# The Scalar engine's per-tile completion marker in the hand-synchronised subject-conditioned residual matmul

A Trainium2 kernel in Tile, reviewed for correctness before it was run.

## The reference

~~~python
import numpy as np
import jax
import jax.numpy as jnp
def _softmax(x, axis=-1):
    return jax.nn.softmax(x, axis=axis)
def _gelu(x):
    return jax.nn.gelu(x, approximate=True)
def _silu(x):
    return jax.nn.silu(x)
def _sigmoid(x):
    return jax.nn.sigmoid(x)
def _layernorm(x, axis=-1, eps=1e-05):
    m = jnp.mean(x, axis=axis, keepdims=True)
    v = jnp.var(x, axis=axis, keepdims=True)
    return (x - m) / jnp.sqrt(v + eps)
def _scatter_add(tgt, idx, src, axis=0):
    return tgt.at[idx].add(src)
def _segment_sum(src, seg, n):
    return jax.ops.segment_sum(src, seg, n)
kernel_name = 'mk_cond_resid_d1_seqx_r2_f87d8e'
def setup_inputs(seed: int=0):
    np.random.seed(seed)
    _w = jnp.asarray
    def _rec_inputs():
        import jax
        import jax.numpy as jnp
        _rk = jax.random.key(seed)
        x = -7.109e-05 + 0.9999 * jax.random.normal(jax.random.fold_in(_rk, 1), (128, 128, 1024), jnp.float32)
        _lenS = 128 - jax.random.randint(jax.random.fold_in(_rk, 7), (128,), 0, max(1, 128 // 4) + 1, jnp.int32)
        _lenS2 = 128 - jax.random.randint(jax.random.fold_in(_rk, 8), (128,), 0, max(1, 128 // 4) + 1, jnp.int32)
        itok_B_0_7 = jax.random.randint(jax.random.fold_in(_rk, 11), (128,), 0, 8, jnp.int32)
        return (x, itok_B_0_7)
    x, itok_B_0_7 = _rec_inputs()
    def _L0_cond_setup():
        import jax, jax.numpy as jnp
        import numpy as np
        B, C, D, T, N_SUBJECTS = (128, 128, 128, 1024, 8)
        key = jax.random.key(seed)
        kx, ks, kw = jax.random.split(key, 3)
        x = jax.random.normal(kx, (B, C, T), dtype=jnp.float32)
        subjects = jax.random.randint(ks, (B,), 0, N_SUBJECTS, dtype=jnp.int64)
        weights = jax.random.normal(kw, (N_SUBJECTS, C, D), dtype=jnp.float32) * (1.0 / C ** 0.5)
        return {'x': x, 'subjects': subjects, 'weights': weights}
    _L0_cond_all = _L0_cond_setup()
    _L0_cond_in = {k: v for k, v in _L0_cond_all.items() if k in ('weights',)}
    del _L0_cond_all
    return {'x': x, 'itok_B_0_7': itok_B_0_7, 'L0_cond_weights': _L0_cond_in['weights']}
def reference(x, itok_B_0_7, L0_cond_weights):
    import jax
    import jax.numpy as jnp
    def _L0_cond_ref(x, subjects, weights):
        import jax, jax.numpy as jnp
        import numpy as np
        B, C, D, T, N_SUBJECTS = (128, 128, 128, 1024, 8)
        w = weights[subjects]
        out = jnp.einsum('bct,bcd->bdt', x, w)
        return out
    x = x + _L0_cond_ref(x, itok_B_0_7, L0_cond_weights)
    return x
_drawn_inputs = setup_inputs
def setup_inputs(seed=0):
    import zlib
    import numpy as np
    out = dict(_drawn_inputs(seed))
    spreads = {}
    factors = {}
    for name, (base, spread) in spreads.items():
        noise = np.random.default_rng([zlib.crc32(name.encode()), seed]).standard_normal(out[name].shape)
        drawn = base * np.exp(spread * noise) if base else spread * noise
        out[name] = jnp.asarray(drawn.astype(out[name].dtype))
    for name, factor in factors.items():
        out[name] = (out[name] * factor).astype(out[name].dtype)
    return out
~~~

## The kernel before

This version read memory that it had not written, or went out of bounds:

~~~text
RuntimeError: Attempt to read data for sbuf tensor mark (id: 7) accessed memory that's uninitialized
~~~

~~~python
from contextlib import ExitStack
import concourse.bass as bass
import concourse.tile as tile
from concourse import mybir
from concourse._compat import with_exitstack
F32 = mybir.dt.float32
I32 = mybir.dt.int32
ALU = mybir.AluOpType
H = 2
P = 2
R = 2
N = 512
IN = 4
OUT = 8
PAIR = 2
WHOLE = 12
DMA = 16
IDLE = 6
ROWS = 8
ALIGN = 4096
QUEUES = {mybir.EngineType.SP: "qSPDynamicHW", mybir.EngineType.Activation: "qActDynamicHW"}
def transfer(nc, engine, out, in_):
    later, nc._always_lower_symbolic_ap = nc._always_lower_symbolic_ap, False
    ins, outs = engine.lower_ap_dma(in_), engine.lower_ap_dma(out)
    nc._always_lower_symbolic_ap = later
    return engine.add_instruction(
        mybir.InstDMACopy(
            name=nc.get_next_instruction_name(),
            engine=engine.engine,
            ins=ins,
            outs=outs,
            mode="Copy",
            cce_op=ALU.bypass,
            queue=QUEUES[engine.engine],
        )
    )
@with_exitstack
def kernel_body(
    ctx: ExitStack,
    tc: tile.TileContext,
    x: bass.AP,
    subjects: bass.AP,
    weights: bass.AP,
    out: bass.AP,
):
    nc = tc.nc
    B, C, T = x.shape
    S, _, D = weights.shape
    A = C // R
    Q = P * H
    NT = B // Q
    SIZE = R * T
    BANKS = SIZE // N
    def sbuf(name, *shape, dtype=F32):
        return ctx.enter_context(nc.sbuf_tensor(name, list(shape), dtype)).ap()
    same = sbuf("same", C, 1, R * D)
    mark = sbuf("mark", 1, 1)
    index = sbuf("index", 1, B + 2 * Q, dtype=I32)
    ws = [[sbuf(f"w{u}{p}", C, 1, R * D) for p in range(P)] for u in range(1)]
    room = -(nc.sbuf_base + -nc.sbuf_base % 32) % ALIGN
    if room:
        sbuf("room", C, room // 4)
    x_in = sbuf("x_in", C, IN * P * SIZE)
    x_out = sbuf("x_out", C, OUT * P * SIZE)
    w_all = sbuf("w_all", C, S, R * D)
    ws += [[sbuf(f"w{u}{p}", C, 1, R * D) for p in range(P)] for u in range(1, 2)]
    w_raw = x_out[:, (OUT * P - 1) * SIZE : (OUT * P - 1) * SIZE + S * D]
    pick = x_out[:, (OUT * P - 1) * SIZE + S * D :].rearrange("c (r p) -> c r p", p=C)[:, :R]
    zeros = x_out[:, (OUT * P - 2) * SIZE : (OUT * P - 2) * SIZE + N]
    given, near, wrap = (
        x_out[:1, (OUT * P - 3) * SIZE + k * B : (OUT * P - 3) * SIZE + (k + 1) * B].bitcast(I32)
        for k in range(3)
    )
    ps = [
        ctx.enter_context(nc.psum_tensor(f"ps{p}", [C, BANKS, N], F32)).ap() for p in range(P)
    ]
    s_given = tc.alloc_semaphore("s_given")
    s_wall = tc.alloc_semaphore("s_wall")
    s_index = tc.alloc_semaphore("s_index")
    s_zeros = tc.alloc_semaphore("s_zeros")
    s_same = tc.alloc_semaphore("s_same")
    s_pick = tc.alloc_semaphore("s_pick")
    s_picked = tc.alloc_semaphore("s_picked")
    s_sort = tc.alloc_semaphore("s_sort")
    s_ready = tc.alloc_semaphore("s_ready")
    s_go = tc.alloc_semaphore("s_go")
    s_eaten = tc.alloc_semaphore("s_eaten")
    s_product, s_added, s_free, s_room = (
        [tc.alloc_semaphore(f"s_{name}{p}") for p in range(P)]
        for name in ("product", "added", "free", "room")
    )
    s_in = [tc.alloc_semaphore(f"s_in{k}") for k in range(IN)]
    s_out = [tc.alloc_semaphore(f"s_out{k}") for k in range(OUT)]
    stores = [(i, 1) for i in range(NT - WHOLE)]
    stores += [(i, PAIR) for i in range(NT - WHOLE, NT, PAIR)]
    stored, counts = {}, [0] * OUT
    for i, n in stores:
        counts[i % OUT] += DMA
        stored[i] = (n, counts[i % OUT])
    def load(k, p, turn=None):
        at = (k % IN * P + p) * SIZE
        first = k * Q + p * H
        if turn is not None:
            first = turn * (IN * Q) + first
        transfer(
            nc,
            nc.scalar,
            x_in[:, at : at + SIZE],
            x[bass.ds(first, H)].rearrange("h (b r) t -> (h b) (r t)", r=ROWS),
        ).then_inc(s_in[k % IN], DMA)
    def store(i, n):
        at = i % OUT * P * SIZE
        return transfer(
            nc,
            nc.sync,
            out[i * Q : (i + n) * Q].rearrange("(g h) (a r) t -> (h a) g (r t)", h=H, r=R),
            x_out[:, at : at + n * P * SIZE].rearrange("a (o f) -> a o f", o=1),
        )
    def subjects_of(at):
        _, subject = nc.values_load_multi_w_load_instructions(
            index[0:1, at],
            engines=[mybir.EngineType.DVE],
            min_val=0,
            max_val=S - 1,
            skip_runtime_bounds_check_because="the index is clamped on the chip above",
        )
        return subject
    def place(u, subject):
        return [
            nc.vector.tensor_tensor(
                ws[u][p][h * A : (h + 1) * A],
                w_all[h * A : (h + 1) * A, bass.ds(subject[p * H + h], 1), :],
                same[h * A : (h + 1) * A],
                ALU.add,
            )
            for p in range(P)
            for h in range(H)
        ]
    def multiply(i):
        nc.tensor.wait_ge(s_go, 1).then_inc(s_go, -1)
        nc.tensor.wait_ge(s_ready, 1).then_inc(s_ready, -1)
        for b in range(BANKS):
            if b < BANKS // 2:
                for p in range(P):
                    nc.tensor.wait_ge(s_free[p], 1 + p).then_inc(s_free[p], -1 - p)
            for r in range(R):
                for p in reversed(range(P)):
                    for h in range(H):
                        bank = b * 2 % BANKS + (b * 2 // BANKS + h) % 2
                        e, t = divmod(bank * N, T)
                        rows = slice(h * A, (h + 1) * A)
                        cols = slice((h ^ p) * A, ((h ^ p) + 1) * A)
                        at = (i % IN * P + p) * SIZE + r * T + t
                        mm = nc.tensor.matmul(
                            ps[p][cols, bank],
                            ws[i % 2][p][rows, 0, r * D + e * A : r * D + (e + 1) * A],
                            x_in[rows, at : at + N],
                            start=r == 0,
                            stop=r == R - 1,
                        )
                        if r == R - 1 and b >= BANKS // 2:
                            mm.then_inc(s_product[p], 1)
    def half_of(slot, half):
        at = slot * (P * SIZE) + half * T
        banks = slice(half * (T // N), (half + 1) * (T // N))
        return at, banks
    def copy(slot, half):
        at, banks = half_of(slot, half)
        return nc.vector.tensor_copy(
            x_out[:, bass.ds(at, T)], ps[0][:, banks].rearrange("d b n -> d (b n)")
        )
    def swap(slot, half, h):
        at, banks = half_of(slot, half)
        return nc.scalar.copy(
            x_out[h * A : (h + 1) * A, bass.ds(at + SIZE, T)],
            ps[1][(1 - h) * A : (2 - h) * A, banks].rearrange("d b n -> d (b n)"),
        )
    def sort(engine, r):
        engine(
            w_all.rearrange("c s (r e a) -> c r s e a", r=R, e=R)[:, r],
            ps[0][:, r * R : (r + 1) * R].rearrange("c g (s a e) -> c (g s) e a", a=A, e=R),
        ).then_inc(s_sort, 1)
    def take(i):
        slot = i % OUT if isinstance(i, int) else i
        nc.scalar.wait_ge(s_room[1], 1).then_inc(s_room[1], -1)
        for half in range(2):
            nc.scalar.wait_ge(s_product[1], H).then_inc(s_product[1], -H)
            for h in range(H):
                swap(slot, half, h).then_inc(s_free[1], 1)
        nc.scalar.copy(mark, mark).then_inc(s_added[1], 1)
    with tc.tile_critical():
        load(0, 0)
        transfer(
            nc,
            nc.scalar,
            w_raw.rearrange("c (s d) -> c s d", s=S),
            weights.rearrange("s c d -> c s d"),
        ).then_inc(s_wall, DMA)
        nc.sync.dma_start(given, subjects.rearrange("(o b) -> o b", o=1)).then_inc(s_given, DMA)
        nc.vector.memset(zeros, 0.0).then_inc(s_zeros, 1)
        nc.tensor.wait_ge(s_zeros, 1)
        for _ in range(IDLE):
            nc.tensor.matmul(ps[P - 1][:, BANKS - 1], zeros[:, :D], zeros, start=True, stop=True)
        nc.vector.memset(index[:, B:], 0).then_inc(s_index, 1)
        nc.gpsimd.wait_ge(s_zeros, 1)
        nc.gpsimd.affine_select(
            pick.rearrange("c r (h b) -> c r h b", h=H),
            zeros[:, : R * C].rearrange("c (r h b) -> c r h b", r=R, h=H),
            [[-1, R], [0, H], [-R, A]],
            ALU.not_equal,
            1.0,
            base=0,
            channel_multiplier=1,
        ).then_inc(s_pick, 1)
        for h in range(H):
            if h:
                nc.gpsimd.wait_ge(s_same, h)
            nc.gpsimd.affine_select(
                same[:, 0, :],
                same[:, 0, :] if h else zeros[:, : R * D],
                [[2 * C, R], [-2 * C, R], [-1, A]],
                ALU.not_equal,
                1.0,
                base=-h * A,
                channel_multiplier=1,
            ).then_inc(s_same, 1)
        for p in range(P):
            nc.gpsimd.wait_ge(s_same, H).then_inc(s_room[p], OUT)
        for k in range(IN):
            for p in range(P):
                if (k, p) != (0, 0):
                    load(k, p)
        nc.tensor.wait_ge(s_pick, 1)
        nc.tensor.wait_ge(s_wall, DMA)
        for r in range(R):
            for g in range(S * D // N):
                nc.tensor.matmul(
                    ps[0][:, r * R + g],
                    pick[:, r],
                    w_raw[:, g * N : (g + 1) * N],
                    start=True,
                    stop=True,
                ).then_inc(s_picked, 1)
        nc.scalar.wait_ge(s_picked, S * D // N * R)
        sort(nc.scalar.copy, 1)
        with nc.scalar.Fori(0, NT // IN - 1) as turn:
            for k in range(IN):
                take((turn * IN + k) % OUT)
                nc.scalar.wait_ge(s_eaten, 1).then_inc(s_eaten, -1)
                for p in range(P):
                    load(IN + k, p, turn)
        for i in range(NT - IN, NT):
            take(i)
        nc.vector.wait_ge(s_given, DMA)
        nc.vector.tensor_scalar(near, given, -S, S - 1, ALU.max, ALU.min).then_inc(s_index, 1)
        nc.vector.wait_ge(s_index, 2)
        nc.vector.tensor_scalar(wrap, near, 0, S, ALU.is_lt, ALU.mult).then_inc(s_index, 1)
        nc.vector.wait_ge(s_index, 3)
        nc.vector.tensor_tensor(index[:, :B], near, wrap, ALU.add).then_inc(s_index, 1)
        for i in range(NT):
            if i - OUT in stored:
                n, count = stored[i - OUT]
                for p in range(P):
                    nc.gpsimd.wait_ge(s_out[i % OUT], count).then_inc(s_room[p], n)
            nc.gpsimd.wait_ge(s_in[i % IN], DMA * P * (i // IN + 1)).then_inc(s_ready, 1)
        for i, n in stores[:-1]:
            for p in range(P):
                nc.sync.wait_ge(s_added[p], i + n)
            store(i, n).then_inc(s_out[i % OUT], DMA)
        nc.vector.wait_ge(s_index, 4)
        subject = subjects_of(slice(0, 2 * Q))
        nc.vector.wait_ge(s_picked, S * D // N * R)
        sort(nc.vector.tensor_copy, 0)
        nc.vector.wait_ge(s_sort, R)
        nc.vector.wait_ge(s_same, H)
        for u in range(2):
            placed = place(u, subject[u * Q : (u + 1) * Q])
            placed[0].then_inc(s_free[0], 1)
            placed[1].then_inc(s_free[1], 2)
            placed[-1].then_inc(s_go, 1)
        with nc.vector.Fori(0, NT // 2) as turn:
            for u in range(2):
                subject = subjects_of(bass.ds(turn * (2 * Q) + (u + 2) * Q, Q))
                slot = (turn * 2 + u) % OUT
                nc.vector.wait_ge(s_room[0], 1).then_inc(s_room[0], -1)
                for half in range(2):
                    nc.vector.wait_ge(s_product[0], H).then_inc(s_product[0], -H)
                    copied = copy(slot, half).then_inc(s_free[0], 1)
                placed = place(u, subject)
                placed[0].then_inc(s_added[0], 1)
                placed[1].then_inc(s_eaten, 1)
                placed[-1].then_inc(s_go, 1)
        with nc.tensor.Fori(0, NT // IN):
            for i in range(IN):
                multiply(i)
    with tc.tile_critical() as waits:
        for i, n in stores[:-1]:
            if i >= NT - OUT:
                nc.scalar.wait_ge(s_out[i % OUT], stored[i][1])
    last = store(*stores[-1])
    tc.add_manual_dep(
        last.ins,
        waits.name,
        mybir.DependencyInfo(mybir.DependencyClass.NoSync, mybir.DependencyReason.SCHED_ONLY),
        reason="the end of the program waits for it",
    )
_INS = ["x", "itok_B_0_7", "L0_cond_weights"]
_OUTS = [((128, 128, 1024), "float32")]
def kernel(**inputs):
    import numpy as _np
    import concourse.bacc as _bacc
    import concourse.tile as _tile
    from concourse import mybir as _mybir
    from concourse.bass_utils import run_bass_kernel_spmd as _run
    nc = _bacc.Bacc("TRN2", target_bir_lowering=False, num_devices=1)
    arrays, args = {}, []
    for name in _INS:
        a = _np.ascontiguousarray(inputs[name])
        arrays[f"in_{name}_dram"] = a
        args.append(nc.dram_tensor(f"in_{name}_dram", a.shape, _mybir.dt.from_np(a.dtype), kind="ExternalInput").ap())
    for i, (shape, dtype) in enumerate(_OUTS):
        dt = _mybir.dt.from_np(_np.dtype(dtype))
        args.append(nc.dram_tensor(f"out_{i}_dram", shape, dt, kind="ExternalOutput").ap())
    with _tile.TileContext(nc) as tc:
        kernel_body(tc, *args)
    r = _run(nc, [arrays], core_ids=[0])
    return r.results[0]["out_0_dram"]
~~~

## The change

The kernel computes `x + W[subject]ᵀx` by adding an identity to each selected weight matrix, so one fp32 matmul also carries the residual. Loads, matmuls, PSUM evacuation and stores run as a ring of tiles under hand-written semaphores. After the Scalar engine's four `swap` copies of a tile, a one-element copy into `mark` raises `s_added[1]`, which tells the store queue that this half of the tile is in `x_out`. The revision takes that element from `same`, a constant tile already filled during setup.

~~~diff
--- before.py
+++ after.py
@@ -186,9 +186,9 @@
         for half in range(2):
             nc.scalar.wait_ge(s_product[1], H).then_inc(s_product[1], -H)
             for h in range(H):
                 swap(slot, half, h).then_inc(s_free[1], 1)
-        nc.scalar.copy(mark, mark).then_inc(s_added[1], 1)
+        nc.scalar.copy(mark, same[:1, 0, :1]).then_inc(s_added[1], 1)
     with tc.tile_critical():
         load(0, 0)
         transfer(
             nc,
~~~

## The check

The check is the build for the chip, then a run in the instruction-level simulator with its race detector on. The run must end, and the outputs must be finite and agree with the reference within bounds. The ways it can end:

A. it passes
B. a data race: two accesses to the same memory (SBUF, PSUM or DRAM) that nothing orders, a PSUM bank conflict among them
C. a semaphore race: a wait that different increments can meet, or an increment or clear that is not ordered with a wait and can change what the wait sees
D. deadlock or hang: instructions wait on each other for ever, whether the build finds the cycle, the simulator stops, or the run times out
E. NaN or inf turns up in an output or on the way
F. wrong values: finite, but they differ from the reference by more than the check allows
G. a read of memory that was never written or still holds another tile's data, or an access out of bounds
H. the build refuses the kernel: no space, an operand or instruction that the hardware rules do not allow, or a check of the builder such as low-precision accumulation
I. the chip stops the program with an error

## The review, before the run

**The changed line.** `nc.scalar.copy(mark, same[:1, 0, :1])` has [1,1] on both sides, fp32, partition 0. `same` is written by two Pool `affine_select` calls, each raising `s_same`, and together they cover all 128×256 elements. Pool then runs `wait_ge(s_same, H).then_inc(s_room[p], OUT)`, and `take` starts with `wait_ge(s_room[1], 1)`. The first marker therefore follows both writes. A second chain gives the same order: DVE waits `s_same`, then `s_go`, PE, `s_product[1]`, ACT. Nothing writes `same` later, and DVE's `place` only reads it. The uninitialised read is gone.

**`mark` itself.** It is now written 32 times and never read. Successive writes come from one in-order engine with no semaphore between them. This is a write after write, with no remaining read after write. This is the place that deserves the least trust, since it depends on how strictly the detector treats one engine's writes. PE's six warm-up matmuls into one bank have the same shape.

**What the marker certifies.** SP waits `s_added[p] >= i + n` and reads what the swaps wrote. This relies on in-order completion on ACT, as `placed[0]` does for DVE's copies. Totals are 32 on each `s_added`.

**PSUM.** Per tile PE takes 2 from `s_free[0]` and 4 from `s_free[1]`.
- The two initial `place` calls supply 2 and 4.
- Each later tile gives 2 from `copy` and 4 from `swap`.
- ACT can raise `s_free[1]` only after `b=2` of tile 0, when both DVE tokens have been consumed, so the two producers cannot be confused.
- `b=0` and `b=2` fill banks 0 and 1 over both partition halves; `b=1` and `b=3` fill banks 2 and 3. Each of the last two steps adds 2 to each `s_product`, matching the two waits for `H`.
- PE writes one half while the reader holds the other. `start` on `r == 0` clears only its own bank and partition half.

**Weights and `x_in`.** PE issues p=1 before p=0, so the last `s_product[0]` covers all matmuls of the tile. DVE then overwrites `ws[u]` and raises `s_eaten`; ACT reloads the slot after that. `s_go` gives 34 and 32 are used; `s_eaten` gives 32 and 28 are used. `s_in` is waited at 32 per turn, which needs both loads. The last load starts at sample 126.

**`x_out` room.** Pool gives 8 + 20×1 + 2×2 = 32 tokens, one per take. At i=28 it waits for `store(20,2)`, whose takes are already released, so there is no cycle. Paired stores use slots 4–5, 6–7, 0–1 and so on, never wrapping. Setup scratch in slots 6 and 7 has been consumed before tiles 6 and 7 overwrite it, through the `s_go` and `s_product` chains.

**End.** The second critical waits for stores 24, 26 and 28 at 64 each. Earlier stores are awaited by Pool. The final store carries no explicit `s_added` wait and relies on Tile's dependency on the critical section; the edit leaves that structure alone.

**Layout and numerics.**
- `x_in[h*64+b, r*1024+t]` is `x[h, 2b+r, t]`.
- `pick` and `sort` give `w[s, 2b+r, 2a+e]`.
- `same` is 1 exactly when a=b and r=e.
- The p=1 column swap is undone by `swap`. The store's `(h a)` merge is legal because 64×2048 = 131072.
- The index is clamped and wrapped to 0..7, and the last look-ahead reads `index[132:136]`, which is zeroed.
- All arithmetic on `x` and the weights is fp32.

**Space and operands.** About 206 KiB per partition, close to the roughly 208 KiB that the Trainium skill's SBUF page gives as usable. The allocation is unchanged from a version that reached simulation.

Chances: A 0.77, B 0.10, C 0.04, D 0.03, E 0.01, F 0.02, G 0.02, H 0.01, I 0.00

Forecast: A

## The result

The version failed with a data race.

~~~text
RaceCondition: Single-core race (core 0)
WRITE(mark) without proper synchronization with prior op WRITE(mark) which is Activation instruction #15, but this WRITE is only synchronized with Activation instructions through #14.
Prior Instruction I-109 : ACT TensorCopy out=[dt.float32@mark_set:[[1, 1], [1, 1]]] in=[dt.float32@same_set:[[256, 1], [1, 1]]]  update:S[s_added1]++1
Current Instruction I-134 : ACT TensorCopy out=[dt.float32@mark_set:[[1, 1], [1, 1]]] in=[dt.float32@same_set:[[256, 1], [1, 1]]]  update:S[s_added1]++1
~~~

## The repair

A later version passed the same check. Against the failing version:

~~~diff
--- before.py
+++ after.py
@@ -54,7 +54,7 @@
     def sbuf(name, *shape, dtype=F32):
         return ctx.enter_context(nc.sbuf_tensor(name, list(shape), dtype)).ap()
     same = sbuf("same", C, 1, R * D)
-    mark = sbuf("mark", 1, 1)
+    mark = sbuf("mark", 1, OUT)
     index = sbuf("index", 1, B + 2 * Q, dtype=I32)
     ws = [[sbuf(f"w{u}{p}", C, 1, R * D) for p in range(P)] for u in range(1)]
     room = -(nc.sbuf_base + -nc.sbuf_base % 32) % ALIGN
@@ -187,7 +187,7 @@
             nc.scalar.wait_ge(s_product[1], H).then_inc(s_product[1], -H)
             for h in range(H):
                 swap(slot, half, h).then_inc(s_free[1], 1)
-        nc.scalar.copy(mark, same[:1, 0, :1]).then_inc(s_added[1], 1)
+        nc.scalar.copy(mark[:, bass.ds(slot, 1)], same[:1, 0, :1]).then_inc(s_added[1], 1)
     with tc.tile_critical():
         load(0, 0)
         transfer(
~~~

## Which parts matter

Each of these was run through the same check:

- only the part of the repair at lines 57 to 57 (from `mark = sbuf("mark", 1, 1)`) of the failing version: was refused by the build ("AssertionError: tensor_copy free size mismatch: AP[0] has 8 elements per partition, AP[1] has 1 elements per partition /   line 325, in kernel: kernel_body(tc, *args) /   line 248, in kernel_body: take((turn * IN + k) % OUT)")
- only the part of the repair at lines 190 to 190 (from `nc.scalar.copy(mark, same[:1, 0, :1]).then_inc(s_added[1], 1)`) of the failing version: was refused by the build ("IndexError: For AP AP { tensor: Py(0x7f37282a1800), offset: Int(0), ap: BoxedI64Pairs([[1, 1], [1, 1]]), const_val: None, runtime_checks: RuntimeChecks(None), dep_tracking_offset: None }, index DynSlice(start=RuntimeValue(val=BinaryOp(left=RuntimeValue(val=BinaryOp(left=RuntimeValue(val=RegisterHandles(handles=(RegisterHandle(name="Activation_Activation_tile_subject_residual_kernel_fori_97_i_snap_100", engine=Activation),)), min_val=0, max_val=6, guaranteed_mod_val=0, out_of_modulus=1), right=RuntimeValue(val=4, min_val=4, max_val=4, guaranteed_mod_val=0")

## Why

**The fault.** `nc.scalar.copy(mark, same[:1, 0, :1]).then_inc(s_added[1], 1)` runs once per tile, and `mark = sbuf("mark", 1, 1)` holds a single element. Every marker therefore writes the same four bytes. Nothing that the Scalar engine has waited on by the next marker proves that the previous one has finished.

**Which instructions.** Count the Scalar engine's work without its waits and register steps, starting at 1. `load(0, 0)` and the weight transfer are 2, and the other seven loads bring it to 9. `sort(nc.scalar.copy, 1)` is 10, the four swaps of the first `take` are 11 to 14, and its marker is 15. This tally fits the message's "#15" and "through #14". On it, the prior write is the marker of tile 0 and the current write is the marker of tile 1.

**Why through #14.** Each tile on PE takes 2 from `s_free[1]` at `b=0` and 2 more at `b=1`. The two initial `place` calls supply 4, which tile 0 uses. Tile 1 must use the four increments of tile 0's swaps.

PE raises `s_product[1]` only at `b=2` and `b=3`, after both waits. When `take` of tile 1 passes `nc.scalar.wait_ge(s_product[1], H)`, it has heard that all four swaps of tile 0 ended, which is instruction 14. The marker raises only `s_added[1]`, and only SP waits on that.

The news comes back to the Scalar engine by a longer path: SP's store, `s_out`, Pool, then `s_room[1]`. Pool adds no further room before its trip `i=8`, so the news arrives at tile 8. The first eight tiles live on the initial `OUT` tokens, which say nothing about markers. The detector does not accept the Scalar engine's program order as completion between two writes.

**The repair.** `mark` becomes `OUT` elements wide and each marker writes `mark[:, bass.ds(slot, 1)]`. Neighbouring markers now touch different elements. An element is written again eight tiles later, after `nc.scalar.wait_ge(s_room[1], 1)`.

- For tile 8, that token follows store 0, which waited for `s_added[1] >= 1`.
- Paired stores keep the rule: `store(20,2)` waits for 22 markers before it frees room for tiles 28 and 29.

This is a real order through existing semaphores, so the check is met and not merely silenced.

**Which lines matter.** Both are needed, because each alone is refused by the build. The wider `mark` alone fails with 8 elements against 1. The indexed write alone fails with an `IndexError`; the printed message is cut off before its reason, but a slot index can run past the end of a one-element tensor. Neither partial run reached the simulator, so they show only that the lines depend on each other.

**Not settled.** No run shows whether keeping one element and adding a Scalar wait for the previous marker would also pass (not run). The version before stopped at the uninitialised read, so whether it would have met the same race was also not run.

## On a chip

No harm to the output follows from the code: every marker writes the same constant element of `same`, and nothing reads `mark`, so the order in which the writes land cannot show. Whether two such Scalar writes can land out of order on the chip is not shown.

## The review in hindsight

The review named the cause and chose another letter. It wrote: "Successive writes come from one in-order engine with no semaphore between them. This is a write after write, with no remaining read after write." It called this the least trusted place, yet gave B only 0.10.

The unchecked assumption was that an in-order engine orders its own writes for the detector. The comparison beside it was "PE's six warm-up matmuls into one bank have the same shape." That is a different engine. The repaired version keeps those matmuls and passes, so they are no guide to the Scalar engine.

The code would have shown the gap by following the marker's one increment. `s_added[1]` is waited on only by SP and returns through `s_room[1]` eight tiles later, while the `s_free[1]` and `s_product[1]` chain reaches only the last swap. The review had counted both chains for other buffers and did not apply them to `mark`.

Its findings that the uninitialised read was gone and that the room tokens balance hold up. The repair rests on those same tokens.

## What to carry to other kernels

When a dummy instruction exists only to raise a semaphore, treat its scratch output as a buffer like any other and ask what orders each write against the one before. In this check, program order on the Scalar engine did not order two writes to the same bytes; the version that passed has a semaphore path from the earlier write back to that engine before the bytes are written again. Follow that path to the exact instruction whose increment it carries, since here a path that stopped one instruction short failed. Giving the scratch one element per slot of an existing ring can let the ring's own tokens supply the order; check that the token that frees a slot is raised after a wait on the marker that last wrote that slot's element.
